# A change to a kernel

A Trainium2 kernel in raw Bass. Each change is traced through the code before it is run; then its result is given, and at the end why.

## The inputs

From the reference program:

~~~python
kernel_name = 'mk_hybrid_d1_jaxref_r8_a1f707'
~~~

The reference program's inputs, by name, type and shape:

~~~text
L0_attn_a_x: float32 [8, 512, 128]
L0_attn_a_Wq: float32 [128, 128]
L0_attn_a_Wk: float32 [128, 128]
L0_attn_a_Wv: float32 [128, 128]
L0_attn_a_g_scale: float32 []
L0_attn_b_Wq: float32 [128, 1024]
L0_attn_b_Wk: float32 [128, 1024]
L0_attn_b_Wv: float32 [128, 1024]
L0_attn_b_Wo: float32 [1024, 128]
L0_attn_b_rel_bias_table: float32 [32, 16]
L0_ffn_w_router: float32 [128, 8]
L0_ffn_w1: float32 [8, 128, 512]
L0_ffn_b1: float32 [8, 512]
L0_ffn_w2: float32 [8, 512, 128]
L0_ffn_b2: float32 [8, 128]
~~~

## The kernel

This version passes the check below. Parts that the changes do not touch are left out, as marked.

~~~python
import math
from contextlib import ExitStack
import numpy as np
import concourse.bass as bass
from concourse import mybir
F32 = mybir.dt.float32
F32R = mybir.dt.float32r
BF16 = mybir.dt.bfloat16
I32 = mybir.dt.int32
ALU = mybir.AluOpType
ACT = mybir.ActivationFunctionType
AX = mybir.AxisListType
P = 128
B, S, D = 8, 512, 128
TB = S // P
NT = B * TB
N_TOK = B * S
HEADS = 16
DA = D // HEADS
VW = 32
DH = 64
PAIRS = HEADS // 2
GROUPS = HEADS // 4
HID = 512
HC = HID // P
E_N, TOPK = 8, 2
CAP = int(1.5 * 4 * 256 * TOPK / E_N)
CT = CAP // P
N_SLOT = E_N * CAP
ROW = D + 2
LN_EPS = 1e-5
# ... lines 32 to 34 left out
REL = 1024
WREL = S + (TB - 1) * P
class Signal:
    BASE = 1
    made = []
    def __init__(self, sem, per, primed=True):
        self.sem, self.per, self.base = sem, per, self.BASE if primed else 0
        if primed:
            Signal.made.append(self)
    def at(self, b, k):
        return self.base + b * self.per + k
def prime(eng):
    while Signal.made:
        eng.sem_inc(Signal.made.pop().sem, Signal.BASE)
def wait(eng, signal, b, k):
    eng.wait_ge(signal.sem, signal.at(b, k))
class Chain:
    def __init__(self, eng, sem):
        self.eng, self.sem, self.n = eng, sem, 0
# ... lines 54 to 61 left out
class NormSignals:
    def __init__(self, sem, tag):
        self.step = Signal(sem(f"ln_step_{tag}"), 2 * TB)
        self.var = Signal(sem(f"ln_var_{tag}"), 1)
        self.rstd = Signal(sem(f"ln_rstd_{tag}"), 1)
        self.ready = Signal(sem(f"xn_ready_{tag}"), TB)
# ... lines 68 to 88 stand in the diff
                            ALU.pow).then_inc(sig.rstd.sem, 1)
class Router:
    STATS, MOMENTS, VAR, ROWS, TURNED = TB, 2 * TB, 2 * TB + 1, 3 * TB + 1, 3 * TB + 2
    TOP, SHIFTED = TURNED + 1, TURNED + 2
    FIRST, SECOND = SHIFTED + 1, SHIFTED + 7
    CHOSEN = SHIFTED + 12
    BEFORE = CHOSEN + 1 + TB
# ... lines 96 to 103 stand in the diff
            return own(name, [P, *lead, TB, E_N])
        self.stats, self.moments = own("ln_stats", [P, TB, 6]), own("ln_moments", [P, TB, 2])
        self.var, self.rstd = own("ln_vareps", [P, TB]), own("ln_r", [P, TB])
        self.rows = own("rows", [P, TOPK, TB, ROW])
        self.xT = own("xT", [D, S])
        self.w = own("w_router", [D, E_N])
        self.shifted, self.ex, self.ex2, self.eq, self.rank, self.chosen = [
            wide(n) for n in ("shifted", "ex", "ex2", "eq", "rank", "chosen")]
        self.oh, self.prod = wide("oh", TOPK), wide("prod", TOPK)
        self.over, self.place = wide("over"), wide("place")
        self.before = own("before", [P, TB + 1, E_N])
        self.rev, self.base = own("rev", [P, E_N]), own("base", [P, E_N])
        self.token_no = own("token_no", [P, NT, 1], I32)
        self.top, self.wm, self.tot, self.rtot = [own(n, [P, TB]) for n in ("top", "wm", "tot", "rtot")]
        self.m, self.addr = own("m", [P, TOPK, TB]), own("addr", [P, TOPK, TB])
        self.slot = own("slot", [P, TOPK, TB], I32)
        self.const, self.w_in = sem(f"r_const{f}"), sem(f"r_w_in{f}")
        self.step = Signal(sem(f"r_step{f}"), self.SLOTS)
        self.pow_done = Signal(sem(f"r_pow{f}"), 1)
        self.turn_ps, self.logit_ps, self.count_ps = [Signal(sem(f"r_{n}{f}"), 1) for n in ("turn", "logits", "counts")]
        self.ex_ready = Signal(sem(f"r_ex{f}"), 1)
# ... lines 125 to 130 stand in the diff
        return t.unsqueeze(1).to_broadcast([P, TB, E_N])
    def load(self, sp):
        sp.dma_start(self.w[:, :], self.g["w_router"]).then_inc(self.w_in, 16)
    def constants(self, pool):
        nc = self.nc
        nc.gpsimd.iota(self.rev[:, :], pattern=[[-1, E_N]], base=E_N, channel_multiplier=0,
                       allow_small_or_imprecise_dtypes=True).then_inc(self.const, 1)
        nc.gpsimd.iota(self.base[:, :], pattern=[[CAP, E_N]], base=0, channel_multiplier=0,
                       allow_small_or_imprecise_dtypes=True).then_inc(self.const, 1)
        nc.gpsimd.iota(self.token_no[:, :, :], pattern=[[P, NT], [0, 1]], base=0,
                       channel_multiplier=1).then_inc(self.const, 1)
# ... lines 142 to 148 stand in the diff
        dve.sem_inc(self.g["passed"], 1)
        for i in range(TB):
            V.bn_aggr(self.moments[:, i, :], self.stats[:, i, :]).then_inc(self.step.sem, 1)
        wait(dve, self.step, b, self.MOMENTS)
        V.tensor_scalar_add(self.var[:, :], self.moments[:, :, 1], LN_EPS).then_inc(self.step.sem, 1)
    def norm_rows(self, dve, b):
# ... lines 155 to 161 stand in the diff
        wait(dve, self.turn_ps, b, 1)
        self.nc.vector.tensor_copy(self.xT[:, :], turned).then_inc(self.step.sem, 1)
    def shift(self, dve, b, logits):
        V = self.nc.vector
        wait(dve, self.logit_ps, b, 1)
        V.tensor_reduce(self.top[:, :], logits, AX.X, ALU.max).then_inc(self.step.sem, 1)
        wait(dve, self.step, b, self.TOP)
        V.tensor_tensor(self.shifted[:, :, :], logits, self.per_tile(self.top[:, :]), ALU.subtract).then_inc(self.step.sem, 1)
    def pick(self, dve, b, k):
        V, step = self.nc.vector, self.step
        values, at = ((self.ex, self.FIRST), (self.ex2, self.SECOND))[k]
        if k == 0:
            wait(dve, self.ex_ready, b, 1)
        V.tensor_reduce(self.m[:, k, :], values[:, :, :], AX.X, ALU.max).then_inc(step.sem, 1)
        wait(dve, step, b, at)
        V.tensor_tensor(self.eq[:, :, :], values[:, :, :], self.per_tile(self.m[:, k, :]), ALU.is_equal).then_inc(step.sem, 1)
        wait(dve, step, b, at + 1)
        V.tensor_tensor(self.rank[:, :, :], self.eq[:, :, :], self.per_expert(self.rev[:, :]), ALU.mult).then_inc(step.sem, 1)
# ... lines 180 to 185 left out
        if k == 0:
            V.scalar_tensor_tensor(out=self.ex2[:, :, :], in0=self.oh[:, 0, :, :], scalar=-2.0, in1=self.ex[:, :, :],
                                   op0=ALU.mult, op1=ALU.add).then_inc(step.sem, 1)
            wait(dve, step, b, at + 5)
    def run_counts(self, dve, b):
        V, step = self.nc.vector, self.step
        V.tensor_tensor(self.chosen[:, :, :], self.oh[:, 0, :, :], self.oh[:, 1, :, :], ALU.add).then_inc(step.sem, 1)
        V.tensor_copy(self.before[:, 0, :], self.before[:, TB, :]).then_inc(step.sem, 1)
# ... lines 194 to 201 left out
        V, step = self.nc.vector, self.step
# ... lines 203 to 211 left out
        V, step = self.nc.vector, self.step
# ... lines 213 to 215 left out
    def address(self, dve, b):
        V, step = self.nc.vector, self.step
# ... lines 218 to 230 left out
    def turn(self, pe, b, turned, free):
        wait(pe, self.step, b, self.ROWS)
        free()
        for i in range(TB):
            last = self.nc.tensor.transpose(turned[:, i * P:(i + 1) * P], self.rows[:, 0, i, 0:D], self.g["ident"][:, :])
        last.then_inc(self.turn_ps.sem, 1)
    def logits(self, pe, b, out, free):
        wait(pe, self.step, b, self.TURNED)
        pe.wait_ge(self.w_in, 16)
        free()
        for i in range(TB):
            last = self.nc.tensor.matmul(out[:, i * E_N:(i + 1) * E_N], self.xT[:, i * P:(i + 1) * P], self.w[:, :],
                                         start=True, stop=True)
        last.then_inc(self.logit_ps.sem, 1)
    def counts(self, pe, b, out, free):
        wait(pe, self.step, b, self.BEFORE)
        free()
        self.nc.tensor.matmul(out, self.g["upper"][:, :], self.chosen[:, :, :].rearrange("p t e -> p (t e)"),
                              start=True, stop=False)
        self.nc.tensor.matmul(out, self.g["ones"][:, :], self.before[:, 0:TB, :].rearrange("p t e -> p (t e)"),
                              start=False, stop=True).then_inc(self.count_ps.sem, 1)
    def exps(self, act, b):
# ... lines 253 to 273 left out
def setup(nc, g, sem):
    ident, ident_low, upper = g["ident"], g["ones"], g["upper"]
# ... lines 276 to 278 left out
    blank, rows = g["blank"], g["rows"]
    with ExitStack() as mem:
        onehot = mem.enter_context(nc.sbuf_tensor("bucket_onehot", [BUCKETS, REL], F32))
        table = mem.enter_context(nc.sbuf_tensor("bias_table", [BUCKETS, HEADS], F32))
        rows_ps = mem.enter_context(nc.psum_tensor("bias_rows_ps", [HEADS, REL], F32))
        block = mem.enter_context(nc.Block())
# ... lines 285 to 295 left out
        def _(act):
            act.wait_ge(table_ps, 1)
            for q in range(2):
                nc.scalar.activation(rows[:, q * 512:q * 512 + 512], rows_ps[:, q * 512:q * 512 + 512],
                                     ACT.Copy, scale=-1.0).then_inc(table_sb, 1)
# ... lines 301 to 303 left out
        def _(pe):
            pe.wait_ge(table_in, 32)
            for q in range(2):
                last = nc.tensor.matmul(rows_ps[:, q * 512:q * 512 + 512], table[:, :],
                                        onehot[:, q * 512:q * 512 + 512], start=True, stop=True)
            last.then_inc(table_ps, 1)
# ... lines 310 to 324 left out
def attention_a(nc, g, sem):
    ctx = ExitStack()
    with ctx:
        def sb(name, shape, dt=F32):
            return ctx.enter_context(nc.sbuf_tensor(name, shape, dt))
# ... lines 330 to 336 stand in the diff
        xn_ready = Signal(sem("xn_ready_a"), TB)
        xn = sb("xn_a", [P, TB, D])
# ... lines 339 to 354 left out
        probs = [sb(f"probs_a{n}", [P, 4, 2 * S]) for n in range(2)]
# ... lines 356 to 363 left out
        o_ps = ps("o_ps", S)
# ... lines 365 to 375 left out
        v_ready = Signal(sem("v_ready"), GROUPS)
# ... lines 377 to 385 left out
        NCH = 32
# ... lines 387 to 390 left out
        p_ready = Signal(sem("p_ready"), NCH)
        av_done = Signal(sem("av_done"), 8)
# ... lines 393 to 395 left out
        res_done = Signal(sem("res_done_a"), 4)
        q_dram, k_dram = g["q_parts"], g["k_parts"]
        block = ctx.enter_context(nc.Block())
# ... lines 399 to 412 left out
                sp.sem_inc(g["passed_sp"], 1)
# ... lines 414 to 429 left out
                sp.sem_inc(g["passed_sp"], 1)
# ... lines 431 to 435 left out
                    sp.sem_inc(g["passed_sp"], 1)
# ... lines 437 to 605 left out
            def finish(b, grp):
                wait(dve, oT_ps, b, grp + 1)
                o_t = t_ps[:, :].rearrange("p (t h w) -> p t h w", t=TB, h=4)
                nc.vector.reciprocal(inv_sum[:, :, :], o_t[:, :, :, DA]).then_inc(on_step.sem, 1)
                wait(dve, on_step, b, 2 * grp + 1)
                nc.vector.tensor_tensor(o_norm[:, :, :, :], o_t[:, :, :, 0:DA],
                                        inv_sum[:, :, :].unsqueeze(3).to_broadcast([P, TB, 4, DA]),
                                        ALU.mult).then_inc(on_step.sem, 1)
                wait(dve, on_step, b, 2 * grp + 2)
                x_part = x_res[:, bass.ds(b * TB, TB), grp * 4 * DA:(grp + 1) * 4 * DA]
                nc.vector.tensor_tensor(x_part, x_part, o_norm[:, :, :, :].rearrange("p t h d -> p t (h d)"),
                                        ALU.add).then_inc(res_done.sem, 1)
# ... lines 618 to 687 left out
        def _(pe):
            pe.wait_ge(w_in, 48)
            for n in range(3):
                last = nc.tensor.transpose(t_ps[:, n * P:(n + 1) * P], w_raw[:, n, :], g["ident"][:, :])
# ... lines 692 to 700 left out
                        last = nc.tensor.transpose(aux_ps[:, i * P:(i + 1) * P], xn[:, i, :], g["ident"][:, :])
# ... lines 702 to 735 left out
            def values(b, q, n):
                grp, half = q // 2, q % 2
                if n == 0:
                    wait(pe, p_ready, b, 4 * q + 4)
                    if half == 0:
                        wait(pe, v_ready, b, grp + 1)
                        wait(pe, o_copied, b, grp)
                for hh in range(4):
                    last = nc.tensor.matmul(o_ps[hh * VW:(hh + 1) * VW, :],
                                            v_ext[:, half * 2 + n, grp * 4 + hh, :],
                                            probs[q % 2][:, hh, n * S:(n + 1) * S],
                                            start=(half == 0 and n == 0), stop=(half == 1 and n == 1),
                                            skip_group_check=True)
                if n == 1:
                    last.then_inc(av_done.sem, 1)
# ... lines 751 to 761 left out
            counts = aux_ps[:, S + TB * E_N:S + 2 * TB * E_N]
# ... lines 763 to 797 left out
def experts(nc, g, sem, f, target):
    ctx = ExitStack()
    with ctx:
        def sb(name, shape, dt=F32):
            return ctx.enter_context(nc.sbuf_tensor(f"{name}_f{f}", shape, dt))
        def ps(name, cols):
            return ctx.enter_context(nc.psum_tensor(f"{name}_f{f}", [P, cols], F32))
        two = range(2)
        w1, w2 = sb("w1", [D, E_N, HID]), sb("w2", [P, E_N, HC, D])
        loaded = [sem(f"e_loaded{f}_{e}") for e in range(E_N)]
        rows = sb("rows", [P, E_N, CT, ROW])
# ... lines 809 to 817 left out
        o_ps, ob_ready, og_ready, sent = (sem(f"{n}{f}") for n in ("o_ps", "ob_ready", "og_ready", "e_sent"))
        there = 16 * 3
        b1, b2 = g["e_b1"], g["e_b2"]
        block = ctx.enter_context(nc.Block())
        @block.sync
        def _(sp):
            src = g["slots"][f].rearrange("(e c p) w -> e p c w", e=E_N, p=P)
# ... lines 825 to 828 left out
            if f == 0:
# ... lines 830 to 834 left out
                for h in range(HEADS):
                    row = flat[h, P - 1:P - 1 + P * (REL - 1)].rearrange("(p r) -> p r", r=REL - 1)[:, 0:WREL]
                    sp.dma_start(wb["bias"][:, h, :], row).then_inc(wb["loaded"], 16)
        @block.tensor
        def _(pe):
            def turn(e):
                pe.wait_ge(loaded[e], there)
                if e >= 1:
                    pe.wait_ge(rT_ready, e)
                for c in range(CT):
                    last = nc.tensor.transpose(T_ps[:, c * P:(c + 1) * P], rows[:, e, c, 0:D], g["ident"][:, :])
                last.then_inc(rT_ps, 1)
# ... lines 847 to 855 left out
            for e in range(E_N):
# ... lines 857 to 861 left out
                for c in range(CT):
                    for m in range(HC):
                        last = nc.tensor.matmul(O_ps[e % 2][:, c * D:(c + 1) * D], hT[e % 2][:, m, c * P:(c + 1) * P],
# ... lines 865 to 882 left out
        def _(dve):
            for e in range(E_N):
                dve.wait_ge(o_ps, e + 1)
                if e >= 2:
                    dve.wait_ge(og_ready, e - 1)
                nc.vector.tensor_tensor(o_b[e % 2][:, :, :], O_ps[e % 2][:, 0:CT * D].rearrange("p (c d) -> p c d", d=D),
                                        b2[:, e, :].unsqueeze(1).to_broadcast([P, CT, D]), ALU.add).then_inc(ob_ready, 1)
                dve.wait_ge(loaded[e], there)
                dve.wait_ge(ob_ready, e + 1)
                nc.vector.tensor_tensor(o_g[:, e, :, :], o_b[e % 2][:, :, :],
                                        rows[:, e, :, D:D + 1].to_broadcast([P, CT, D]), ALU.mult).then_inc(og_ready, 1)
        @block.gpsimd
        def _(pool):
            for e in range(E_N):
# ... lines 897 to 899 left out
                for c in range(CT):
                    nc.gpsimd.indirect_dma_start(target, bass.IndirectOffsetOnAxis(ap=rows[:, e, c, ROW - 1:ROW].bitcast(I32), axis=0),
                                                 o_g[:, e, c, :], None, bounds_check=N_TOK - 1, oob_is_err=False,
                                                 compute_op=ALU.add).then_inc(sent, 16)
            pool.wait_ge(sent, 16 * CT * E_N)
def attention_b(nc, g, sem):
    ctx = ExitStack()
    with ctx:
        def sb(name, shape, dt=F32):
            return ctx.enter_context(nc.sbuf_tensor(name, shape, dt))
# ... lines 910 to 985 stand in the diff
                row = g["inv_rows"][n]
# ... lines 987 to 1009 stand in the diff
            batch(0, False, True)
            for b in range(1, B - 1):
# ... lines 1012 to 1014 left out
            sp.wait_ge(x_out, 16 * B)
        @block.gpsimd
# ... lines 1017 to 1037 left out
        def _(pe):
            pe.wait_ge(g["wb"]["loaded"], 16 * (4 + HEADS))
            def rows_T(b):
                wait(pe, ln.ready, b, TB)
                since(pe, qk_ready, b, 0)
                for i in range(TB):
                    last = nc.tensor.transpose(m_ps[:, i * P:(i + 1) * P], xn[:, i, :], g["ident"][:, :])
                last.then_inc(xT_ps.sem, 1)
            def make_v(b, m):
                if m == 0:
                    wait(pe, xT_ready, b, 1)
# ... lines 1049 to 1056 stand in the diff
            def project(b, n, part):
                if part == 1:
                    wait(pe, qk_ready, b, 2 * n + 1)
# ... lines 1060 to 1069 stand in the diff
                n, i = k // TB, k % TB
                if i == 0:
                    wait(pe, qk_ready, b, 2 * n + 2)
                since(pe, low_ready, b, 2 * k - 2)
                for s in two:
# ... lines 1075 to 1110 stand in the diff
                if (d, part) == X_AT:
                    rows_T(b)
# ... lines 1113 to 1119 stand in the diff
                at = laps(b, s, more)
                for part in two:
                    for e, d in at:
                        if 0 <= d < ND:
# ... lines 1124 to 1146 stand in the diff
                for d in range(FIRST, LAST):
                    step(b, d, True, b - 1)
            for d in range(FIRST, LAST):
# ... lines 1150 to 1156 stand in the diff
                since(act, qk_ps, b, 0)
                wait(act, xT_ps, b, 1)
                nc.scalar.activation(xT[:, :], m_ps[:, :], ACT.Copy).then_inc(xT_ready.sem, 1)
# ... lines 1160 to 1166 stand in the diff
                if part == 0:
                    since(act, s_ready, b, 4 * n - 4)
# ... lines 1169 to 1185 stand in the diff
                if (d, part) == X_AT:
                    copy_xT(b)
                elif (d, part) in V_AT:
                    copy_v(b, V_AT[d, part])
                elif pair_of(d) is not None:
                    copy_qk(b, pair_of(d), part)
            def step(b, s, more, routed=None):
# ... lines 1193 to 1200 stand in the diff
                                exps(e, 2 * d, 0)
                    for e, d in at:
# ... lines 1203 to 1205 left out
                    for e, d in at:
                        if 0 <= d < ND:
# ... lines 1208 to 1212 left out
            for d in range(LEAD, LAST):
                step(0, d, d >= FIRST)
            for b in range(1, B - 1):
                for d in range(FIRST, LAST):
                    step(b, d, True, b - 1)
            for d in range(FIRST, LAST):
                step(B - 1, d, False, B - 2)
            r.exps(act, B - 1)
# ... lines 1221 to 1228 stand in the diff
                for i in range(TB):
                    nc.vector.bn_aggr(lnb["moments"][:, i, :], lnb["stats"][:, i, :]).then_inc(ln.step.sem, 1)
                wait(dve, ln.step, b, 2 * TB)
                nc.vector.tensor_scalar_add(lnb["var"][:, :], lnb["moments"][:, :, 1], LN_EPS).then_inc(ln.var.sem, 1)
            def norm_rows(b):
# ... lines 1234 to 1271 stand in the diff
                    r.norm_stats(dve, b)
                    r.norm_moments(dve, b)
                if d == ROUTE["rows"]:
                    r.norm_rows(dve, b)
                if d == ROUTE["copy"]:
                    r.copy_turned(dve, b, turned)
                if d == ROUTE["shift"]:
                    r.shift(dve, b, tiles(logits))
                if d == ROUTE["pick"]:
                    for k in range(TOPK):
                        r.pick(dve, b, k)
                if d == ROUTE["runs"]:
                    r.run_counts(dve, b)
                    r.weigh(dve, b)
                if d == ROUTE["take"]:
                    r.take_counts(dve, b, tiles(counts))
                if d == ROUTE["address"]:
                    r.address(dve, b)
# ... lines 1290 to 1320 stand in the diff
            dve.wait_ge(g["wb"]["loaded"], 16 * (4 + HEADS))
# ... lines 1322 to 1328 stand in the diff
                for d in range(FIRST, LAST):
                    step(b, d, True, b - 1)
            for d in range(FIRST, LAST):
                step(B - 1, d, False, B - 2)
            for d in R_STEPS:
                routing(B - 1, d)
def build(nc, g):
    ctx = ExitStack()
    with ctx:
        def sem(name):
# ... lines 1339 to 1345 stand in the diff
        g["neg_half"] = sb("neg_half", [P, NT])
        g["e_b1"] = sb("e_b1", [P, E_N, HC])
        g["e_b2"] = sb("e_b2", [P, E_N, D])
        g["scratch"] = sb("const_flag", [P, 1])
        g["consts_ready"] = sem("consts_ready")
        g["passed"] = sem("passed")
        g["passed_sp"] = sem("passed_sp")
# ... lines 1353 to 1355 left out
        g["k_parts"] = nc.dram_tensor("k_parts", (3, DA, HEADS, S), BF16, kind="Internal").ap()
        g["inv_rows"] = nc.dram_tensor("inv_rows", (PAIRS, 2, TB, P), F32, kind="Internal").ap()
# ... lines 1358 to 1363 stand in the diff
            attention_a(nc, g, sem)
        with ExitStack() as late:
            def hold(name, shape):
                return late.enter_context(nc.sbuf_tensor(name, shape, F32))
            g["wb"] = dict(wq=hold("wq", [D, HEADS * DH]), wk=hold("wk", [D, HEADS * DH]), wv=hold("wv", [D, HEADS * DH]),
                           wo=hold("wo", [P, PAIRS, D]), bias=hold("bias", [P, HEADS, WREL]), loaded=sem("wb_in"))
            experts(nc, g, sem, 0, g["x_mid"])
# ... lines 1371 to 1402 left out
~~~

## The check

Each version is built for the chip and then run in the instruction-level simulator with its race detector on. The run must end, and the outputs must be finite and agree with the reference within bounds. A version can fail by a data race, a semaphore race, a deadlock, NaN or inf, wrong values, a read of memory that it has not written, or a refusal by the build. The simulator fills memory that was never written with NaN and refuses most reads of bytes that still belong to an earlier tile. The race detector takes semaphore waits and drains, with what follows from them, as order. Queue order serves between TensorE's matmuls and transposes, except in the row-tile case below; on another engine it does not order a compute instruction's write after an earlier compute instruction's read, whatever the distance. It also counts as data races, when nothing orders them, two engines on one PSUM bank and 32-partition quadrant, reads included; two matmuls from different row tiles of one tiling mode into one bank and quadrant; and two Pool instructions in which different Q7 cores both read or both write the same 16 partitions, the cores being counted from each operand's start partition. A wait on an engine's compute instruction covers its earlier compute instructions. Most reads of SBUF or PSUM bytes last written under another tensor's name are refused, padding included.

## Change 1, to the kernel above

~~~diff
--- before.py
+++ after.py
@@ -68,21 +68,6 @@
 def norm_buffers(sb, tag):
     return dict(stats=sb(f"ln_stats_{tag}", [P, TB, 6]), moments=sb(f"ln_moments_{tag}", [P, TB, 2]),
                 var=sb(f"ln_vareps_{tag}", [P, TB]), rstd=sb(f"ln_r_{tag}", [P, TB]))
-def norm_vector(nc, dve, g, sig, buf, b, out_of, free_out):
-    x_res = g["x_res"]
-    for i in range(TB):
-        nc.vector.bn_stats(buf["stats"][:, i, :], x_res[:, b * TB + i, :]).then_inc(sig.step.sem, 1)
-    wait(dve, sig.step, b, TB)
-    dve.sem_inc(g["passed"], 1)
-    for i in range(TB):
-        nc.vector.bn_aggr(buf["moments"][:, i, :], buf["stats"][:, i, :]).then_inc(sig.step.sem, 1)
-    wait(dve, sig.step, b, 2 * TB)
-    nc.vector.tensor_scalar_add(buf["var"][:, :], buf["moments"][:, :, 1], LN_EPS).then_inc(sig.var.sem, 1)
-    free_out()
-    wait(dve, sig.rstd, b, 1)
-    for i in range(TB):
-        nc.vector.tensor_scalar(out_of(i), x_res[:, b * TB + i, :], buf["moments"][:, i, 0:1],
-                                buf["rstd"][:, i:i + 1], ALU.subtract, ALU.mult).then_inc(sig.ready.sem, 1)
 def norm_pool(nc, pool, g, sig, buf, b):
     wait(pool, sig.var, b, 1)
     nc.gpsimd.tensor_tensor(buf["rstd"][:, :], buf["var"][:, :], g["neg_half"][:, 0:TB],
@@ -96,8 +81,8 @@
     GATES, TOKENS = BEFORE + 3, BEFORE + 4
     OVER, PLACE = BEFORE + 5, BEFORE + 6
     SLOTS = BEFORE + 10
-    def __init__(self, nc, g, sb, sem, f):
-        self.nc, self.g, self.f = nc, g, f
+    def __init__(self, nc, g, sb, sem, f, x, held):
+        self.nc, self.g, self.f, self.x, self.held = nc, g, f, x, held
         def own(name, shape, dt=F32):
             return sb(f"{name}_r{f}", shape, dt)
         def wide(name, *lead):
@@ -125,6 +110,8 @@
         self.copied = Signal(sem(f"r_copied{f}"), 1)
         self.scattered = Signal(sem(f"r_scattered{f}"), 16 * TOPK * TB, primed=False)
         self.rows_free = Signal(sem(f"r_rows_free{f}"), 1)
+    def x_tile(self, b, i):
+        return self.x[:, (b % self.held) * TB + i, :]
     def per_tile(self, t):
         return t.unsqueeze(2).to_broadcast([P, TB, E_N])
     def per_expert(self, t):
@@ -142,7 +129,7 @@
         nc.gpsimd.memset(self.before[:, TB, :], 0.0).then_inc(self.const, 1)
     def norm_stats(self, dve, b):
         for i in range(TB):
-            self.nc.vector.bn_stats(self.stats[:, i, :], self.g["x_res"][:, b * TB + i, :]).then_inc(self.step.sem, 1)
+            self.nc.vector.bn_stats(self.stats[:, i, :], self.x_tile(b, i)).then_inc(self.step.sem, 1)
     def norm_moments(self, dve, b):
         V = self.nc.vector
         wait(dve, self.step, b, self.STATS)
@@ -155,7 +142,7 @@
         wait(dve, self.pow_done, b, 1)
         wait(dve, self.rows_free, b, 0)
         for i in range(TB):
-            self.nc.vector.tensor_scalar(self.rows[:, 0, i, 0:D], self.g["x_res"][:, b * TB + i, :],
+            self.nc.vector.tensor_scalar(self.rows[:, 0, i, 0:D], self.x_tile(b, i),
                                          self.moments[:, i, 0:1], self.rstd[:, i:i + 1],
                                          ALU.subtract, ALU.mult).then_inc(self.step.sem, 1)
     def copy_turned(self, dve, b, turned):
@@ -330,7 +317,7 @@
         def ps(name, cols):
             return ctx.enter_context(nc.psum_tensor(name, [P, cols], F32))
         x_res = g["x_res"]
-        r = Router(nc, g, sb, sem, 0)
+        r = Router(nc, g, sb, sem, 0, x_res, B)
         stats, moments = sb("ln_stats_a", [P, NT, 6]), sb("ln_moments_a", [P, NT, 2])
         var, rstd = sb("ln_vareps_a", [P, NT]), sb("ln_r_a", [P, NT])
         ln_step, ln_var, ln_rstd = sem("ln_step_a"), sem("ln_var_a"), sem("ln_rstd_a")
@@ -910,76 +897,102 @@
         def ps(name, cols):
             return ctx.enter_context(nc.psum_tensor(name, [P, cols], F32))
         two = range(2)
+        HELD, RING, BLK = 3, 4, 32
+        NB = S // BLK
         ln = NormSignals(sem, "b")
         lnb = norm_buffers(sb, "b")
-        x_res = g["x_res"]
+        x_ring = sb("x_ring", [P, HELD * TB, D])
         xn = sb("xn_b", [P, TB, D])
         xT = sb("xT_b", [D, S])
         wq, wk, wv, wo, bias = (g["wb"][name] for name in ("wq", "wk", "wv", "wo", "bias"))
         v = sb("v_b", [P, TB, HEADS * DH])
         qT = [sb(f"qT{n}", [P, S]) for n in two]
         kT = [sb(f"kT{n}", [P, S]) for n in two]
-        biased = [[sb(f"biased{m}{s}", [P, S]) for s in two] for m in two]
+        tile = [[sb(f"tile{m}{s}", [P, S]) for s in two] for m in range(RING)]
         inv_pad = [sb(f"inv_pad{n}", [P, 32]) for n in two]
         inv_turned = [sb(f"inv_turned{n}", [P, 32]) for n in two]
         low = [sb(f"low{n}", [P, 2, TB]) for n in two]
-        probs = [sb(f"probs_b{n}", [P, 2, TB, S]) for n in two]
         sums = [sb(f"sums{n}", [P, 2, TB]) for n in two]
         inv_row = [sb(f"inv_row{n}", [P, S]) for n in two]
-        pT = [[sb(f"pT{m}{s}", [P, S]) for s in two] for m in range(TB)]
+        pT = [sb(f"pT{n}", [P, TB, S]) for n in two]
+        blocks = [sb(f"blocks{n}", [P, NB, TB, BLK]) for n in two]
+        crossed = [sb(f"crossed{n}", [P, TB, P // BLK, TB, BLK]) for n in two]
         ctxT = sb("ctxT", [P, PAIRS, S])
         s_ps = [[ps(f"s_ps{m}{s}", S) for s in two] for m in two]
-        p_ps = [ps(f"p_ps{s}", S) for s in two]
+        p_ps = ps("p_ps", S)
+        r_ps = ps("r_ps", S)
         o_ps = ps("o_psb", S)
         m_ps = ps("m_ps", S)
         NS = PAIRS * TB
-        x_in = [sem(f"x_in{n}") for n in range(2)]
+        x_in = [sem(f"x_in{n}") for n in range(HELD)]
         x_out = sem("x_out")
-        r = Router(nc, g, sb, sem, 1)
+        r = Router(nc, g, sb, sem, 1, x_ring, HELD)
         xT_ps, xT_ready = Signal(sem("xT_ps_b"), 1), Signal(sem("xT_ready_b"), 1)
         v_ps, v_ready = Signal(sem("v_ps_b"), 2 * TB), Signal(sem("v_ready_b"), 2 * TB)
         qk_ps, qk_ready = Signal(sem("qk_ps_b"), 2 * PAIRS), Signal(sem("qk_ready_b"), 2 * PAIRS)
         s_ready = Signal(sem("s_ready_b"), NS)
         low_ready = Signal(sem("low_ready"), 2 * NS)
         p_ready = Signal(sem("p_ready_b"), 2 * NS)
-        pT_ps = Signal(sem("pT_ps"), 2 * NS)
-        pT_ready = [Signal(sem(f"pT_ready{s}"), NS) for s in two]
-        av_done = Signal(sem("av_done_b"), NS)
+        pT_ps, pT_ready = Signal(sem("pT_ps"), NS), Signal(sem("pT_ready"), NS)
+        blocked = Signal(sem("blocked"), NS)
+        crossed_in = [sem(f"crossed_in{n}") for n in two]
+        CROSS = 16 * TB * (P // BLK)
+        av_done = Signal(sem("av_done_b"), PAIRS)
         pad_clear = sem("pad_clear")
         inv_ready, inv_done = Signal(sem("inv_ready"), PAIRS), Signal(sem("inv_done"), PAIRS)
         inv_out = Signal(sem("inv_out"), 64 * PAIRS, primed=False)
-        inv_in = Signal(sem("inv_in"), 32 * PAIRS, primed=False)
+        inv_in = [sem(f"inv_in{n}") for n in two]
         ctx_ready = Signal(sem("ctx_ready"), PAIRS)
         y_done, res_done = Signal(sem("y_done_b"), 1), Signal(sem("res_done_b"), 1)
         block = ctx.enter_context(nc.Block())
         ND = NS // 2
-        LEAD, FIRST, LAST = -2, 3, 19
+        LEAD, FIRST, LAST = -2, 4, 20
         X_AT = (-2, 0)
         V_AT = {(-2, 1): 0, (0, 0): 1, (0, 1): 2, (2, 0): 3, (4, 0): 4, (6, 0): 5, (8, 0): 6, (10, 0): 7}
-        Y_AT = (2 + ND, 1)
+        Y_AT = (3 + ND, 1)
         def pair_of(d):
             n = (d + 1) // 2
             return n if d % 2 == 1 and 0 <= n < PAIRS else None
         def laps(b, s, more):
             return [(b, s)] + ([(b + 1, s - ND)] if more else [])
-        turned, logits, counts = m_ps[:, :], m_ps[:, 0:TB * E_N], m_ps[:, TB * E_N:2 * TB * E_N]
+        turned, logits, counts = r_ps[:, :], r_ps[:, 0:TB * E_N], r_ps[:, TB * E_N:2 * TB * E_N]
         def tiles(t):
             return t.rearrange("p (t e) -> p t e", e=E_N)
-        ROUTE = dict(stats=19, rows=21, turn=(22, 1), copy=22, logits=(24, 1), shift=24,
-                     exps=25, pick=25, runs=27, counts=(28, 1), take=28, address=29)
-        R_STEPS = range(19, 30)
+        ROUTE = dict(stats=20, rows=22, turn=(23, 1), copy=23, logits=(24, 1), shift=24,
+                     exps=25, pick=26, runs=28, counts=(29, 1), take=29, address=30)
+        R_STEPS = range(20, 31)
         def since(eng, signal, b, k):
             if not (isinstance(b, int) and b == 0 and k <= 0):
                 wait(eng, signal, b, k)
         def own(s):
             return slice(s * DH, (s + 1) * DH)
+        def crossings(b, n):
+            return CROSS * ((b * PAIRS + n) // 2 + 1)
+        def x_tiles(b):
+            return x_ring[:, (b % HELD) * TB:(b % HELD + 1) * TB, :]
         @block.sync
         def _(sp):
             prime(sp)
             x_mid = g["x_mid"].rearrange("(t p) d -> p t d", p=P)
-            sp.dma_start(x_res[:, 0:TB, :], x_mid[:, 0:TB, :]).then_inc(x_in[0], 16)
-            sp.dma_start(x_res[:, TB:NT, :], x_mid[:, TB:NT, :]).then_inc(x_in[1], 16)
+            def load_x(b):
+                if b >= HELD:
+                    wait(sp, r.step, b - HELD, r.ROWS)
+                    sp.wait_ge(x_out, 16 * (b - HELD + 1))
+                    sp.sem_inc(g["passed_sp"], 1)
+                sp.dma_start(x_tiles(b), x_mid[:, b * TB:(b + 1) * TB, :]).then_inc(x_in[b % HELD], 16)
+            for b in range(HELD):
+                load_x(b)
             r.load(sp)
+            def cross(b, n):
+                wait(sp, blocked, b, TB * (n + 1))
+                since(sp, av_done, b, n - 1)
+                sp.sem_inc(g["passed_sp"], 1)
+                src = blocks[n % 2][:, :, :, :].rearrange("p (c m) i j -> p c m (i j)", m=P // BLK)
+                dst = crossed[n % 2][:, :, :, :, :].rearrange("p c a i j -> p c a (i j)")
+                for a in range(P // BLK):
+                    for m in range(P // BLK):
+                        sp.dma_start(dst[m * BLK:(m + 1) * BLK, :, a, :],
+                                     src[a * BLK:(a + 1) * BLK, :, m, :]).then_inc(crossed_in[n % 2], 16)
             def inverse_rows(b, n):
                 wait(sp, inv_done, b, n + 1)
                 sp.sem_inc(g["passed_sp"], 1)
@@ -987,23 +1000,26 @@
                 for k in range(4):
                     sp.dma_start(row.rearrange("s t (k j) -> (s t) k j", k=4)[:, k, :],
                                  inv_turned[n % 2][32 * k:32 * k + 2 * TB, :]).then_inc(inv_out.sem, 16)
+                cross(b, n)
                 wait(sp, inv_out, b, 64 * (n + 1))
                 sp.sem_inc(g["passed_sp"], 1)
                 since(sp, ctx_ready, b, n - 1)
                 sp.sem_inc(g["passed_sp"], 1)
                 for s in two:
                     sp.dma_start(inv_row[n % 2][own(s), :],
-                                 row[s].rearrange("t p -> (t p)").unsqueeze(0).to_broadcast([DH, S])).then_inc(inv_in.sem, 16)
+                                 row[s].rearrange("t p -> (t p)").unsqueeze(0).to_broadcast([DH, S])).then_inc(inv_in[n % 2], 16)
             def store_x(b):
                 wait(sp, res_done, b, 1)
                 sp.sem_inc(g["passed_sp"], 1)
                 sp.dma_start(g["out"].rearrange("b (t p) d -> b p t d", p=P)[bass.ds(b, 1), :, :, :].rearrange("o p t d -> (o p) t d"),
-                             x_res[:, bass.ds(b * TB, TB), :]).then_inc(x_out, 16)
+                             x_tiles(b)).then_inc(x_out, 16)
             def batch(b, before, more):
                 for n in range(1, PAIRS):
                     inverse_rows(b, n)
                     if n == 2 and before:
                         store_x(b - 1)
+                    if n == 3 and before and b + 2 < B:
+                        load_x(b + 2)
                 if more:
                     inverse_rows(b + 1, 0)
             inverse_rows(0, 0)
@@ -1049,8 +1065,6 @@
                 else:
                     wait(pe, qk_ready, b, {1: 2, 3: 4, 4: 6, 5: 8, 6: 10, 7: 12}.get(m, 2))
                     wait(pe, v_ready, b, m)
-                    if m == 4:
-                        wait(pe, res_done, 0, b)
                 i, half = m % TB, m // TB
                 nc.tensor.matmul(m_ps[:, :], xT[:, i * P:(i + 1) * P], wv[:, half * S:(half + 1) * S],
                                  start=True, stop=True).then_inc(v_ps.sem, 1)
@@ -1060,10 +1074,6 @@
                 else:
                     wait(pe, v_ready, b, {0: 1, 1: 3, 2: 4, 3: 5, 4: 6, 5: 7, 6: 8, 7: 8}[n])
                     since(pe, qk_ready, b, 2 * n)
-                    if n == 2:
-                        wait(pe, res_done, 0, b)
-                    if n in (4, 5, 7) and not (isinstance(b, int) and b == 0):
-                        wait(pe, r.step, b - 1, {4: r.TURNED, 5: r.SHIFTED, 7: r.PLACE}[n])
                 nc.tensor.matmul(m_ps[:, :], (wq, wk)[part][:, n * P:(n + 1) * P], xT[:, :],
                                  start=True, stop=True).then_inc(qk_ps.sem, 1)
             def scores(b, k):
@@ -1075,36 +1085,34 @@
                     last = nc.tensor.matmul(s_ps[k % 2][s][:, :], qT[n % 2][own(s), i * P:(i + 1) * P],
                                             kT[n % 2][own(s), :], start=True, stop=True)
                 last.then_inc(s_ready.sem, 1)
-            def turn(b, t):
-                n, kt = t // TB, t % TB
-                if kt == 0:
-                    wait(pe, p_ready, b, 8 * n + 8)
-                for s in two:
-                    since(pe, pT_ready[s], b, t)
-                    for i in range(TB):
-                        last = nc.tensor.transpose(p_ps[s][:, i * P:(i + 1) * P],
-                                                   probs[n % 2][:, s, i, kt * P:(kt + 1) * P], g["ident"][:, :])
-                    last.then_inc(pT_ps.sem, 1)
-            def values(b, t):
-                n, kt = t // TB, t % TB
-                if kt == 0:
-                    since(pe, ctx_ready, b, n)
-                    if n % TB == 0:
-                        wait(pe, v_ready, b, n + TB)
-                for s in two:
-                    wait(pe, pT_ready[s], b, t + 1)
-                for s in two:
-                    h = 2 * n + s
-                    last = nc.tensor.matmul(o_ps[own(s), :], v[:, kt, h * DH:(h + 1) * DH], pT[t % TB][s][:, :],
-                                            start=(kt == 0), stop=(kt == TB - 1), skip_group_check=True)
+            def turn(b, k):
+                wait(pe, p_ready, b, 2 * k + 1)
+                since(pe, pT_ready, b, k)
+                for kt in range(TB):
+                    last = nc.tensor.transpose(p_ps[:, kt * P:(kt + 1) * P],
+                                               tile[k % RING][0][:, kt * P:(kt + 1) * P], g["ident"][:, :])
+                last.then_inc(pT_ps.sem, 1)
+            def values(b, n):
+                since(pe, ctx_ready, b, n)
+                if n % TB == 0:
+                    wait(pe, v_ready, b, n + TB)
+                wait(pe, pT_ready, b, TB * (n + 1))
+                pe.wait_ge(crossed_in[n % 2], crossings(b, n))
+                for kt in range(TB):
+                    moved = (pT[n % 2][:, kt, :].rearrange("p (i a j) -> p i a j", i=TB, j=BLK),
+                             crossed[n % 2][:, kt, :, :, :].rearrange("p a i j -> p i a j"))
+                    for s in two:
+                        h = 2 * n + s
+                        last = nc.tensor.matmul(o_ps[own(s), :], v[:, kt, h * DH:(h + 1) * DH], moved[s],
+                                                start=(kt == 0), stop=(kt == TB - 1), skip_group_check=True)
                 last.then_inc(av_done.sem, 1)
-            def output(b, more):
+            def output(b):
                 wait(pe, ctx_ready, b, PAIRS)
-                if more:
-                    wait(pe, v_ready, b + 1, 4)
+                if b >= 1:
+                    wait(pe, r.step, b - 1, r.PLACE)
                 for i in range(TB):
                     for n in range(PAIRS):
-                        last = nc.tensor.matmul(m_ps[:, i * D:(i + 1) * D], ctxT[:, n, i * P:(i + 1) * P], wo[:, n, :],
+                        last = nc.tensor.matmul(r_ps[:, i * D:(i + 1) * D], ctxT[:, n, i * P:(i + 1) * P], wo[:, n, :],
                                                 start=(n == 0), stop=(n == PAIRS - 1))
                 last.then_inc(y_done.sem, 1)
             def extra(b, d, part, more):
@@ -1113,7 +1121,7 @@
                 elif (d, part) in V_AT:
                     make_v(b, V_AT[d, part])
                 elif (d, part) == Y_AT:
-                    output(b, more)
+                    output(b)
                 elif pair_of(d) is not None:
                     project(b, pair_of(d), part)
             def step(b, s, more, routed=None):
@@ -1124,23 +1132,22 @@
                             scores(e, 2 * d + part)
                 for part in two:
                     for e, d in at:
-                        if 0 <= d - 2 < ND:
-                            turn(e, 2 * (d - 2) + part)
+                        if 0 <= d - 1 < ND:
+                            turn(e, 2 * (d - 1) + part)
                     for e, d in at:
                         extra(e, d, part, more)
                     if routed is not None:
-                        routing(routed, s + ND, part, True)
+                        routing(routed, s + ND, part)
                 for e, d in at:
-                    if d % 2 == 1 and 0 <= d - 3 < ND:
-                        for kt in range(TB):
-                            values(e, 2 * (d - 3) + kt)
-            def routing(b, d, part, busy):
+                    if d % 2 == 0 and 0 <= d - 4 < ND:
+                        values(e, d // 2 - 2)
+            def routing(b, d, part):
                 if (d, part) == ROUTE["turn"]:
-                    r.turn(pe, b, turned, lambda: wait(pe, v_ready, b + 1, 6) if busy else None)
+                    r.turn(pe, b, turned, lambda: wait(pe, res_done, b, 1))
                 elif (d, part) == ROUTE["logits"]:
-                    r.logits(pe, b, logits, lambda: wait(pe, v_ready, b + 1, 7) if busy else None)
+                    r.logits(pe, b, logits, lambda: None)
                 elif (d, part) == ROUTE["counts"]:
-                    r.counts(pe, b, counts, lambda: wait(pe, qk_ready, b + 1, 14) if busy else None)
+                    r.counts(pe, b, counts, lambda: None)
             for d in range(LEAD, LAST):
                 step(0, d, d >= FIRST)
             for b in range(1, B - 1):
@@ -1150,7 +1157,7 @@
                 step(B - 1, d, False, B - 2)
             for d in R_STEPS:
                 for part in two:
-                    routing(B - 1, d, part, False)
+                    routing(B - 1, d, part)
         @block.scalar
         def _(act):
             def copy_xT(b):
@@ -1160,7 +1167,7 @@
             def copy_v(b, m):
                 i, half = m % TB, m // TB
                 if i == 0:
-                    since(act, av_done, b, -NS // 2 if half == 0 else 0)
+                    since(act, av_done, b, -PAIRS // 2 if half == 0 else 0)
                 wait(act, v_ps, b, m + 1)
                 nc.scalar.activation(v[:, i, half * S:(half + 1) * S], m_ps[:, :], ACT.Copy).then_inc(v_ready.sem, 1)
             def copy_qk(b, n, part):
@@ -1169,17 +1176,19 @@
                 wait(act, qk_ps, b, 2 * n + part + 1)
                 nc.scalar.activation((qT, kT)[part][n % 2][:, :], m_ps[:, :], ACT.Copy,
                                      scale=(-1.0 / math.sqrt(DH), 1.0)[part]).then_inc(qk_ready.sem, 1)
-            def copy_pT(b, t):
-                since(act, av_done, b, t - 3)
-                wait(act, pT_ps, b, 2 * t + 1)
-                nc.scalar.activation(pT[t % TB][0][:, :], p_ps[0][:, :], ACT.Copy).then_inc(pT_ready[0].sem, 1)
+            def copy_pT(b, k):
+                n, i = k // TB, k % TB
+                if i == 0:
+                    since(act, av_done, b, n - 1)
+                wait(act, pT_ps, b, k + 1)
+                nc.scalar.activation(pT[n % 2][:, :, i * P:(i + 1) * P], p_ps[:, :].rearrange("p (c q) -> p c q", c=TB),
+                                     ACT.Copy).then_inc(pT_ready.sem, 1)
             def exps(b, k, s):
                 n, i = k // TB, k % TB
                 if i == 0 and s == 0:
-                    since(act, pT_ps, b, 8 * n - 8)
                     since(act, inv_ready, b, n - 1)
                 wait(act, low_ready, b, 2 * k + s + 1)
-                nc.scalar.activation(probs[n % 2][:, s, i, :], biased[k % 2][s][:, :], ACT.Exp,
+                nc.scalar.activation(tile[k % RING][s][:, :], tile[k % RING][s][:, :], ACT.Exp,
                                      bias=low[n % 2][:, s, i:i + 1], scale=-1.0,
                                      accum_out=sums[n % 2][:, s, i:i + 1]).then_inc(p_ready.sem, 1)
             def extra(b, d, part):
@@ -1193,8 +1202,8 @@
                 at = laps(b, s, more)
                 for part in two:
                     for e, d in at:
-                        if 0 <= d - 2 < ND:
-                            copy_pT(e, 2 * (d - 2) + part)
+                        if 0 <= d - 1 < ND:
+                            copy_pT(e, 2 * (d - 1) + part)
                     if part == 0:
                         for e, d in at:
                             if 0 <= d < ND:
@@ -1221,8 +1230,9 @@
         @block.vector
         def _(dve):
             def norm_stats(b):
+                dve.wait_ge(x_in[b % HELD], 16 * (b // HELD + 1))
                 for i in range(TB):
-                    nc.vector.bn_stats(lnb["stats"][:, i, :], x_res[:, b * TB + i, :]).then_inc(ln.step.sem, 1)
+                    nc.vector.bn_stats(lnb["stats"][:, i, :], x_tiles(b)[:, i, :]).then_inc(ln.step.sem, 1)
             def norm_moments(b):
                 wait(dve, ln.step, b, TB)
                 dve.sem_inc(g["passed"], 1)
@@ -1234,38 +1244,40 @@
                 wait(dve, xT_ps, 0, b)
                 wait(dve, ln.rstd, b, 1)
                 for i in range(TB):
-                    nc.vector.tensor_scalar(xn[:, i, :], x_res[:, b * TB + i, :], lnb["moments"][:, i, 0:1],
+                    nc.vector.tensor_scalar(xn[:, i, :], x_tiles(b)[:, i, :], lnb["moments"][:, i, 0:1],
                                             lnb["rstd"][:, i:i + 1], ALU.subtract, ALU.mult).then_inc(ln.ready.sem, 1)
             def lowest(b, k, s):
                 n, i = k // TB, k % TB
                 h, off = 2 * n + s, (TB - 1 - i) * P
-                since(dve, p_ready, b, 2 * k - 3 + s)
+                since(dve, (pT_ps, blocked)[s], b, k - RING + 1)
                 if s == 0:
                     wait(dve, s_ready, b, k + 1)
                 dve.sem_inc(g["passed"], 1)
-                nc.vector.tensor_tensor_reduce(out=biased[k % 2][s][:, :], in0=s_ps[k % 2][s][:, :],
+                nc.vector.tensor_tensor_reduce(out=tile[k % RING][s][:, :], in0=s_ps[k % 2][s][:, :],
                                                in1=bias[:, h, off:off + S], scale=1.0, scalar=3.0e38,
                                                op0=ALU.add, op1=ALU.min,
                                                accum_out=low[n % 2][:, s, i:i + 1]).then_inc(low_ready.sem, 1)
-            def copy_pT(b, t):
-                since(dve, av_done, b, t - 3)
-                wait(dve, pT_ps, b, 2 * t + 2)
-                nc.vector.tensor_copy(pT[t % TB][1][:, :], p_ps[1][:, :]).then_inc(pT_ready[1].sem, 1)
+            def block(b, k):
+                n, i = k // TB, k % TB
+                if i == 0 and b * PAIRS + n >= 2:
+                    dve.wait_ge(crossed_in[n % 2], crossings(b, n) - CROSS)
+                wait(dve, p_ready, b, 2 * k + 2)
+                nc.vector.transpose(blocks[n % 2][:, :, i, :], tile[k % RING][1][:, :]).then_inc(blocked.sem, 1)
             def invert(b, n):
                 wait(dve, p_ready, b, 8 * n + 8)
                 nc.vector.reciprocal(inv_pad[n % 2][:, 0:2 * TB], sums[n % 2][:, :, :].rearrange("p s t -> p (s t)")).then_inc(inv_ready.sem, 1)
                 wait(dve, inv_ready, b, n + 1)
                 nc.vector.transpose(inv_turned[n % 2][:, :], inv_pad[n % 2][:, :]).then_inc(inv_done.sem, 1)
             def finish(b, n):
-                wait(dve, inv_in, b, 32 * (n + 1))
+                dve.wait_ge(inv_in[n % 2], 32 * ((b * PAIRS + n) // 2 + 1))
                 if n == 0:
                     wait(dve, y_done, 0, b)
-                wait(dve, av_done, b, 4 * n + 4)
+                wait(dve, av_done, b, n + 1)
                 nc.vector.tensor_tensor(ctxT[:, n, :], o_ps[:, :], inv_row[n % 2][:, :], ALU.mult).then_inc(ctx_ready.sem, 1)
             def residual(b):
                 wait(dve, y_done, b, 1)
-                x_b = x_res[:, bass.ds(b * TB, TB), :]
-                nc.vector.tensor_tensor(x_b, x_b, m_ps[:, :].rearrange("p (t d) -> p t d", d=D), ALU.add).then_inc(res_done.sem, 1)
+                x_b = x_tiles(b)
+                nc.vector.tensor_tensor(x_b, x_b, r_ps[:, :].rearrange("p (t d) -> p t d", d=D), ALU.add).then_inc(res_done.sem, 1)
             def routing(b, d):
                 if d == ROUTE["stats"]:
                     wait(dve, res_done, b, 1)
@@ -1290,31 +1302,30 @@
             def step(b, s, more, routed=None):
                 at = laps(b, s, more)
                 for e, d in at:
-                    if 4 <= d < 4 + ND and d % 2 == 0:
-                        finish(e, d // 2 - 2)
+                    if 5 <= d < 5 + ND and d % 2 == 1:
+                        finish(e, (d - 5) // 2)
                 for part in two:
                     for e, d in at:
                         if 0 <= d < ND:
                             for s_ in two:
                                 lowest(e, 2 * d + part, s_)
                     for e, d in at:
-                        if 0 <= d - 2 < ND:
-                            copy_pT(e, 2 * (d - 2) + part)
+                        if 0 <= d - 1 < ND:
+                            block(e, 2 * (d - 1) + part)
                     for e, d in at:
                         if part == 0 and 2 <= d < 2 + ND and d % 2 == 0:
                             invert(e, d // 2 - 1)
                 for e, d in at:
                     if d == LAST - 1:
                         residual(e)
-                    if more and d == 11:
+                    if more and d == 10:
                         norm_stats(b + 1)
                         norm_moments(b + 1)
-                    if more and d == 13:
+                    if more and d == 12:
                         norm_rows(b + 1)
                 if routed is not None:
                     routing(routed, s + ND)
             dve.wait_ge(pad_clear, 2)
-            dve.wait_ge(x_in[0], 16)
             norm_stats(0)
             norm_moments(0)
             norm_rows(0)
@@ -1322,7 +1333,6 @@
             dve.wait_ge(r.const, 4)
             for d in range(LEAD, FIRST):
                 step(0, d, False)
-            dve.wait_ge(x_in[1], 16)
             for d in range(FIRST, LAST):
                 step(0, d, True)
             for b in range(1, B - 1):
@@ -1339,7 +1349,6 @@
             return ctx.enter_context(nc.semaphore(name))
         def sb(name, shape, dt=F32):
             return ctx.enter_context(nc.sbuf_tensor(name, shape, dt))
-        g["x_res"] = sb("x_res", [P, NT, D])
         g["ident"] = sb("ident", [P, P])
         g["ones"] = sb("ones_sq", [P, P])
         g["upper"] = sb("upper", [P, P])
@@ -1358,6 +1367,7 @@
         g["slots"] = [nc.dram_tensor(f"slots{f}", (N_SLOT, ROW), F32, kind="Internal").ap() for f in range(2)]
         g["x_mid"] = nc.dram_tensor("x_mid", (N_TOK, D), F32, kind="Internal").ap()
         with ExitStack() as early:
+            g["x_res"] = early.enter_context(nc.sbuf_tensor("x_res", [P, NT, D], F32))
             g["blank"] = early.enter_context(nc.sbuf_tensor("blank_rows", [P, CT, ROW], F32))
             g["rows"] = early.enter_context(nc.sbuf_tensor("bias_rows", [HEADS, REL], F32))
             setup(nc, g, sem)
~~~

### Trace

1. Hunks in order.
   - `norm_vector` is deleted.
   - `Router` gains `x, held` and `x_tile`. `norm_stats` and `norm_rows` read through it, and attention_a passes `x_res, B`.
   - attention_b buffers: `x_ring`, `tile` (4 x 2), `pT` (2), `blocks`, `crossed`. PSUM: `p_ps`, `r_ps`, `o_ps`, `m_ps`, four `s_ps`. Semaphores: `blocked`, `crossed_in`, and split `inv_in` and `x_in`.
   - Schedule numbers move to FIRST 4, LAST 20.
   - SP gains `load_x` and `cross`.
   - PE `turn`, `values` and `output` change, and m_ps waits are dropped.
   - ACT `copy_pT` and `exps` change; on DVE `block` replaces `copy_pT`.
   - `x_res` moves into `early`.

2. Space. Removed from attention_b's live set: x_res 16384, biased 8192, probs 32768, pT 16384, in all 73728 bytes per partition. Added: x_ring 6144, tile 16384, pT 16384, blocks 16384, crossed 16384, in all 71680. That is 2048 less. PSUM is 4 + 1 + 1 + 1 + 1 = 8 banks, as before. Printed uses of `g["x_res"]` lie only in attention_a. Lines 1371 on are left out.

3. Layout of the second head. `nc.vector.transpose(blocks[n % 2][:, :, i, :], tile[k % RING][1][:, :])` transposes 32x32 blocks (the Trainium skill's VectorE page: each block independently). So blocks[32a+c', 4c+m, i, r] = tile_i[32a+r, 128c+32m+c']. `cross` copies `src[a*32.., :, m, :]`, shape [32, 4, 128], to `dst[m*32.., :, a, :]`, also [32, 4, 128]. The result is crossed[32m+c', c, a, i, r]: partition is the key in chunk c, query is 128i+32a+r. `"p a i j -> p i a j"` restores query order. Every (m, a) pair is copied, so no element stays unwritten. Output [128,16,32] against input [128,512] has equal counts; the Trainium skill does not state a shape check. The matmul's moving operand has three free dims of 4, 4, 32: 512 columns, one bank.

4. Is the tile ring safe? `since(dve, (pT_ps, blocked)[s], b, k - RING + 1)`. For k=4 the wait is count 1, so turn(0) or block(0) is done. For k=31 it is 28, so 0..27 are done, and slot 3's last user was 27. In batch 1, k=0 gives -3 relative, i.e. 29 of batch 0, covering k=28. In-place exps follow `low_ready` 2k+s+1; turn follows p_ready 2k+1, block 2k+2. `low` and `sums` are double buffered; block's p_ready wait already covers pair n-2, and `inv_ready` n-1 guards sums.

5. blocks and crossed. CROSS = 16*4*4 = 256, matching 16 DMAs of 16. For (0,2), block waits 512-256 = 256, so the copy of pair 0 has landed. For (7,7) values waits 256*(63//2+1) = 8192, the 32nd copy. Can two rounds mix on one semaphore? cross(n+2) waits av_done n+1, so values(n) has already passed its wait for round n. The next round cannot satisfy an older wait. `crossed` reuse is closed by `since(sp, av_done, b, n - 1)`.

6. inv_in. Two DMAs give 32; finish waits 32*((8b+n)//2+1). Pair n+2 is issued only after ctx_ready n+1, that is finish(n). inv_pad rewriting in invert(n) at step 2n+2 comes after finish(n-2) at step 2n+1, whose inv_in wait implies inv_done and inv_out of n-2.

7. p_ps and pT. turn(k) waits pT_ready k, so copy k-1 is done. copy_pT at i=0 waits av_done n-1, so values(n-2) has released pT[n%2]. o_ps: values(n) waits ctx_ready n. `copy_v` with -PAIRS//2 = -4 waits for pairs 0..3 of the previous batch (heads 0..7, first half of v); half 1 waits for all 8.

8. m_ps now serves only rows_T, make_v and project. The removed res_done and r.step waits guarded output and routing there, which moved to r_ps. Trip: v0 needs xT_ready; project 0 needs v_ready 1; part 1 needs qk_ready 1; v1 needs qk_ready 2; v2 needs v_ready 2; project 1 needs v_ready 3; rows_T needs all 16 copies of the previous batch. Each overwrite follows its copy.

9. r_ps. output(b) waits `r.step` b-1 at PLACE, the same point that earlier released the bank after counts. turn waits `res_done` b, so residual has read the bank. logits waits TURNED, after copy_turned. counts waits BEFORE, later than SHIFTED, so DVE's read of logits in the same bank is finished. take_counts' body is left out.

10. x_ring. load_x(3) in batch 1 waits router 0 at ROWS (all four tensor_scalars: 3*4+1 = 13) and x_out 16, the store of batch 0. The last is load_x(7) at b=5: router 4, x_out 80. norm_stats(b) waits x_in[b%3] at 16*(b//3+1): b=3 waits 32, b=7 waits x_in[1] at 48, loads 1, 4, 7. residual's in-place write follows y_done, which follows ln.ready.

11. Deadlock question. Laps: batch b runs s=4..19, b+1 has d=s-16. SP's load_x(b+2) stands after inverse_rows(b,3), DVE step 8; router rows of b-1 occur at d=22, s=6, earlier. finish(n) at step 2n+5 needs values(n) at PE step 2n+4, cross(n) after block(4n+3) at step 2n+2, and SP's ctx_ready n-1, finish(n-2) at step 2n+1. All point backward. block(4n) at 2n+1 needs cross(n-2), whose inputs end at step 2n-2. turn(2d-2) needs exps of step d-1. output at (19,1) needs finish(7) at the start of DVE step 19, which needs values(7) at PE step 18. residual follows at the end of that step. norm_stats at 10, rows at 12, and address at s=14 keep the pool order of norm before scatter; the pool's lines are left out.

12. Names. `def block(b, k)` is local to the vector function; `@block.vector` is evaluated outside it, so the decorator is unharmed. `b % self.held` in attention_a with held 8 equals b for integers; its loops are left out.

13. Weighing. No fault follows from the printed lines. The riskiest new access is the cross copy's write of `crossed` beside PE's read, closed by `since(sp, av_done, b, n - 1)` together with `pe.wait_ge(crossed_in[n % 2], crossings(b, n))`. What remains is an unseen builder check on the transpose's shapes. The forecast is a pass.

Verdict before the run: it passes the check (chance of passing: 77 in 100).

### Result

The version passed the check. It also gave the right result on a Trainium2 chip.

## Why change 1 passed

A near version failed with a semaphore race:

~~~text
SemaphoreRace: SP (I-5458) increments semaphore 215:inv_in from 32 to 48 and is not ordered after DVE (I-14024)'s wait for it >= 32, which can be met by SP (I-5429) (incremented it to 16), SP (I-5430) (incremented it to 32) and also by SP (I-5430) (incremented it to 32) and this update: on hardware the wait may pass after either.
~~~

From that version to this one:

~~~diff
--- before.py
+++ after.py
@@ -942,5 +942,5 @@
         inv_ready, inv_done = Signal(sem("inv_ready"), PAIRS), Signal(sem("inv_done"), PAIRS)
         inv_out = Signal(sem("inv_out"), 64 * PAIRS, primed=False)
-        inv_in = Signal(sem("inv_in"), 32 * PAIRS, primed=False)
+        inv_in = [sem(f"inv_in{n}") for n in two]
         ctx_ready = Signal(sem("ctx_ready"), PAIRS)
         y_done, res_done = Signal(sem("y_done_b"), 1), Signal(sem("res_done_b"), 1)
@@ -1008,5 +1008,5 @@
                 for s in two:
                     sp.dma_start(inv_row[n % 2][own(s), :],
-                                 row[s].rearrange("t p -> (t p)").unsqueeze(0).to_broadcast([DH, S])).then_inc(inv_in.sem, 16)
+                                 row[s].rearrange("t p -> (t p)").unsqueeze(0).to_broadcast([DH, S])).then_inc(inv_in[n % 2], 16)
             def store_x(b):
                 wait(sp, res_done, b, 1)
@@ -1270,5 +1270,5 @@
                 nc.vector.transpose(inv_turned[n % 2][:, :], inv_pad[n % 2][:, :]).then_inc(inv_done.sem, 1)
             def finish(b, n):
-                wait(dve, inv_in, b, 32 * (n + 1))
+                dve.wait_ge(inv_in[n % 2], 32 * ((b * PAIRS + n) // 2 + 1))
                 if n == 0:
                     wait(dve, y_done, 0, b)
~~~

The weakest place is the count on `inv_in`. `finish` moved to odd steps 2n+5, while `invert(n)` stays at step 2n+2. So `invert(1)` (step 4) now precedes `finish(0)` (step 5) on DVE. SP may then send pair 1's rows before DVE has passed its wait for pair 0: for that pair in batch 0, `since(sp, ctx_ready, b, n - 1)` adds no wait, and for any pair it waits only for `finish(n-2)`.

In the near version both pairs raised one semaphore. The message shows DVE's wait for >= 32, which the 32 to 48 increment could also meet: by the counts, pair 1's first row DMA against the wait of `finish(0)` in batch 0. In the kernel before the change, `finish` opened step 2n+4, ahead of `invert(n+1)` in that step, and so ordered them.

Here `.then_inc(inv_in[n % 2], 16)` gives each parity its own count. The next DMA on the same semaphore is pair n+2's, held by `ctx_ready` n+1, hence after `finish(n)` has passed its wait for 32*((8b+n)//2+1).

The rule comes from the message. The Trainium skill's DMA page gives the hardware reason: two in-flight DMAs sharing a semaphore can fill each other's count.

The trace in hindsight. The forecast was right. Step 6 decided it: "Pair n+2 is issued only after ctx_ready n+1, that is finish(n)", with 32 per pair. The near version had that wait too; what it lacked was a semaphore per parity, so its next increment was pair n+1's, which nothing held behind `finish(n)` or behind the completion of pair n's row DMAs. It did not say that pair n+1 can run ahead of `finish(n)`, the reason for two semaphores, and step 13 ranked the cross copy as the riskiest access instead. The result settles step 3's doubt about the transpose's shapes, and the doubts in steps 2, 9, 11 and 12, which rested partly on left-out lines.

To carry over. When a schedule change moves a consumer's wait later than the step that starts the next DMA, check whether that DMA raises the same semaphore while ordered neither after the wait nor after the increments that the wait counts. Double-buffered data needs a count per buffer, or an order that holds the next increment back until the wait has passed or the increments it counts have landed.
